# A change to a kernel

A Trainium2 kernel in raw Bass. Each change is traced through the code before it is run; then its result is given, and at the end why.

## The inputs

The reference program's inputs, by name, type and shape:

~~~text
x: float32 [16, 256, 256]
ctx_1024: float32 [16, 256, 256]
mask_BxS2_bk0: bool [16, 256]
L0_attn_ln1_w: float32 [256]
L0_attn_ln1_b: float32 [256]
L0_attn_q_w: float32 [256, 256]
L0_attn_q_b: float32 [256]
L0_attn_k_w: float32 [256, 256]
L0_attn_k_b: float32 [256]
L0_attn_v_w: float32 [256, 256]
L0_attn_v_b: float32 [256]
L0_attn_o_w: float32 [256, 256]
L0_attn_o_b: float32 [256]
L0_attn_ln2_w: float32 [256]
L0_attn_ln2_b: float32 [256]
L0_attn_fc_w: float32 [1024, 256]
L0_attn_fc_b: float32 [1024]
L0_attn_proj_w: float32 [256, 1024]
L0_attn_proj_b: float32 [256]
L0_xattn_Wq: float32 [256, 256]
L0_xattn_bq: float32 [256]
L0_xattn_Wk: float32 [256, 256]
L0_xattn_bk: float32 [256]
L0_xattn_Wv: float32 [256, 256]
L0_xattn_bv: float32 [256]
L0_xattn_Wo: float32 [256, 256]
L0_xattn_bo: float32 [256]
L0_ffn_ew: float32 [6, 3]
L0_ffn_act_w: float32 [6]
L0_ffn_We: float32 [20, 256, 256]
L0_ffn_be: float32 [20, 256]
L0_ffn_Wq: float32 [6, 256, 256]
L0_ffn_Wk: float32 [6, 256, 256]
L0_ffn_Wv: float32 [6, 256, 256]
L0_ffn_Wo: float32 [6, 256, 256]
L0_ffn_ln_g: float32 [256]
L0_ffn_ln_b: float32 [256]
L1_attn_Wq: float32 [256, 256]
L1_attn_Wv: float32 [256, 256]
L1_attn_q_norm_w: float32 [16, 16]
L1_attn_v_norm_w: float32 [16, 16]
L1_xattn_Wq: float32 [256, 256]
L1_xattn_bq: float32 [256]
L1_xattn_Wkv: float32 [512, 256]
L1_xattn_bkv: float32 [512]
L1_xattn_qn_w: float32 [16]
L1_xattn_qn_b: float32 [16]
L1_xattn_kn_w: float32 [16]
L1_xattn_kn_b: float32 [16]
L1_xattn_Wo: float32 [256, 256]
L1_xattn_bo: float32 [256]
L1_ffn_w_freq_real: float32 [256, 256]
L1_ffn_w_freq_imag: float32 [256, 256]
L1_ffn_bias: float32 [256]
~~~

## The kernel

This version passes the check below. Parts that the changes do not touch are left out, as marked.

~~~python
from contextlib import ExitStack
import numpy as np
import concourse.bass as bass
from concourse import mybir
F32 = mybir.dt.float32
BF16 = mybir.dt.bfloat16
U8 = mybir.dt.uint8
ALU = mybir.AluOpType
ACT = mybir.ActivationFunctionType
AX = mybir.AxisListType.X
P = 128
NB = 16
S = 256
D = 256
NS = 3
NC = D // P
NH = 16
DH = D // NH
FH = 8
NODES = 6
MAX_PREV = 5
WINDOW = 64
SPAN = P + WINDOW
MASKED = -1e30
EXP_SET = "natural_log_exp_and_others"
GELU_SET = "gelu_and_others"
def cell_plan():
    plan, first = [], 0
    for c in range(NODES):
        n = min(c + 1, MAX_PREV)
        plan.append(((first + n - 1, first, first + n // 2), (c - 1, c - n, c - n + n // 2)))
        first += n
    return plan
CELL = cell_plan()
W_LOADED = (["a_q", "a_k", "a_v", "a_o"] + [f"fc{j}" for j in range(4)] + [f"proj{j}" for j in range(4)]
            + ["x_q", "x_k", "x_v", "x_o"]
            + [f"{n}{c}" for c in range(NODES) for n in ("eq", "co")]
            + ["r_q", "r_v", "y_q", "y_k", "y_v", "y_o"])
W_GROUPS = {"a": (0, 4), "f": (4, 12), "x": (12, 16), "c": (16, 28), "y": (28, 34)}
W_COMPUTED = [f"{n}{c}" for c in range(NODES) for n in ("cq", "ck", "cv")] + ["fourier"]
WSLOT = {n: i for i, n in enumerate(W_LOADED + W_COMPUTED)}
W_SETUP = ["wr", "wi", "cos", "sin", "nsin"] + [f"{n}{c}" for c in range(NODES)
                                                for n in ("eqT", "ekT", "evT", "wq", "wk", "wv")]
NODE_LOADS = ("eqT", "wq", "ekT", "wk", "evT", "wv")
COLS = (["ln1_w", "ln1_b", "ln2_w", "ln2_b"] + [f"fc_b{j}" for j in range(4)] + ["x_bq", "x_bk", "x_bv"]
        + [f"{n}{c}" for c in range(NODES) for n in ("bq", "bk", "bv")]
        + ["r_vw", "r_qw", "y_qw", "y_qb", "y_kw", "y_kb", "y_bv"])
CSLOT = {n: i for i, n in enumerate(COLS)}
ROWS = ["a_qb", "a_kb", "a_vb", "a_ob", "proj_b", "x_bo", "ln_g", "ln_b", "y_bq", "y_bk", "y_bo", "f_b", "n5_b"]
RSLOT = {n: i for i, n in enumerate(ROWS)}
SLOTS = 10
X, CT, XT = 0, 1, 2
RAW, AGAIN, Z = 6, 7, 7
A_QKV, ELU, MIX, BIG1, BIG2 = (3, 4, 5), (6, 7), 6, (7, 8), (9, 2)
X1, Z2, HIDDEN = 4, 5, 6
X_K, X_V, X_Q = (3, 5), (6, 7), 8
HOME = {-1: XT, 0: 1, 1: 5, 2: 7, 3: 5, 4: XT, 5: 9}
C_K, C_V, C_Q = 3, 6, 8
SQUARES, R_Q, R_QT, R_V, STATE, R_OUT = (4, 7), 8, (4, 7), (6, 3), 8, 9
Y_K, Y_K_SQ, Y_KT, MASKS = 5, 7, (4, 7), 8
Y_Q, Y_Q_SQ, Y_QT, Y_V = 9, 5, (1, 5), (6, 3)
CTX = 9
NMT = {"x": 4, "c": 4, "y": 8}
OUT = 7
PIECES = 16
PH = NC * NH // PIECES
PT0 = NS * SLOTS
SETUP0 = 2 * SLOTS
SSLOT = {f"{n}{c}": SETUP0 + 6 * (c % 3) + j for c in range(NODES) for j, n in enumerate(NODE_LOADS)}
SSLOT.update({n: SETUP0 + j for j, n in enumerate(W_SETUP[:5] + ["arT", "aiT"])})
BANKS, PAIRS, HALVES, LONG = 8, 4, 2, 3
SINGLE = range(4, BANKS)
def quad(n):
    if n < 4:
        return "x", None, n // 2, n % 2
    if n < 16:
        return "c", (n - 4) // 2, (n - 4) % 2, None
    return "y", None, (n - 16) // 2, n % 2
def setup_steps():
    steps = []
    def do(engine, op, a, us, *needs, takes=(), frees=()):
        steps.append((engine, op, a, us, needs, takes, frees))
        return engine, op, a
    def folded(op, a, us, engine, out_us, *needs, also=()):
        p = do("PE", op, a, us, *needs, takes=("misc",))
        return do(engine, op, a, out_us, p, *also, frees=((p, 0),))
    w, node, cb, last, scale = {}, {}, [], {}, []
    w["a"] = do("SP", "w", "a", 3.2)
    def fold(c):
        node[c] = do("SP", "node", c, 4.8, *last.get(c - 3, ()))
        for j, n in enumerate("qkv"):
            folded("fold", (n, c), 1.8, "ACT" if j % 2 else "DVE", 0.6, node[c])
        cb.append(folded("cb", c, 1.2, "DVE", 0.2, node[c]))
        last[c] = tuple(("PE", "fold", (n, c)) for n in "qkv") + (("PE", "cb", c),)
    for c in range(3):
        fold(c)
    w["f"] = do("SP", "w", "f", 6.4)
    w["x"] = do("SP", "w", "x", 3.2)
    for c in range(3, NODES):
        fold(c)
    w["c"] = do("SP", "w", "c", 9.6)
    for c in range(NODES):
        scale.append(do("POOL", "scale", c, 2.1, w["c"]))
    w["y"] = do("SP", "w", "y", 4.8)
    folded("nb", 0, 2.0, "DVE", 0.7, *scale, *cb)
    folded("ob", 0, 1.75, "DVE", 0.8, w["x"], w["y"])
    folded("n5", 0, 0.9, "DVE", 0.4, scale[5], cb[5])
    for n in ("y_q", "y_k"):
        do("DVE", "centre", n, 2.5, w["y"])
    four = do("SP", "fourier", 0, 4.0, *last[3], *last[4])
# ... lines 111 to 113 left out
def entry_steps():
    steps = []
    def do(engine, op, a, us, *needs, takes=(), frees=()):
        steps.append((engine, op, a, us, needs, takes, frees))
        return engine, op, a
    def through(op, a, us, engine, out_us, *needs, also=()):
        p = do("PE", op, a, us, *needs, takes=("misc",))
        return do(engine, op, a, out_us, p, *also, frees=((p, 0),))
    def layer_norm(n, ready, *also):
        st = do("DVE", "ln_st", n, 0.95, ready)
        r = do("ACT", "ln_r", n, 0.5, st)
        return do("DVE", "ln_n", n, 0.6 if n != 5 else 1.2, r, *also)
    load = do("SP", "load", 0, 2.6)
    kept = do("DVE", "kept", 0, 0.6, load)
    ctx_t = through("ctx_t", 0, 0.44, "ACT", 0.48, load)
    z = layer_norm(1, load)
    z_t = through("z_t", 0, 0.44, "ACT", 0.72, z)
    raw = [through("a_qkv", a, 1.75, "DVE", 0.66, z_t, ("PE", "ctx_t", 0), ("SP", "w", "a"), also=(ctx_t,))
           for a in range(3)]
    elu = []
    for a in range(2):
# ... lines 135 to 148 left out
    a_o = through("a_o", 0, 1.75, "DVE", 0.66, o_t, also=(xa,))
    xx = do("POOL", "x+x1", 0, 2.2, a_o)
    z2 = layer_norm(2, a_o)
    z2_t = through("z2_t", 0, 0.44, "ACT", 0.72, z2)
    p = do("PE", "fc", 0, 7.0, z2_t, ("SP", "w", "f"), takes=("score", "score"))
    gelu = do("ACT", "fc", 0, 4.2, p, frees=((p, 0), (p, 1)))
    down = through("down", 0, 7.0, "DVE", 0.66, gelu, also=(xx,))
    clear = do("POOL", "clear", 0, 1.1, ("PE", "down", 0))
    x = layer_norm(3, down)
    x_t = through("x_t", 0, 0.44, "ACT", 0.48, x)
    x_k = through("x_k", 0, 1.75, "ACT", 1.45, ctx_t, ("PE", "z2_t", 0), ("SP", "w", "x"))
    x_v = through("x_v", 0, 1.75, "ACT", 0.6, clear)
    x_q = through("x_q", 0, 1.75, "ACT", 0.72, x_t)
    xb = do("POOL", "x+x_bo", 0, 1.1, x_t, ("DVE", "ob", 0))
# ... lines 163 to 184 left out
    x_o = through("x_o", 0, 1.75, "DVE", 0.66, done[1], done[3], also=(xb,))
    x = layer_norm(4, x_o)
    node = {-1: through("c_t", 0, 0.44, "ACT", 0.48, x)}
    xl = do("POOL", "x+ln_b", 0, 1.1, node[-1])
    ck, cv = {}, {}
    def keys(c):
        ck[c] = through("ck", c, 1.75, "ACT", 0.72, node[CELL[c][1][1]], ("ACT", "fold", ("k", c)),
                        ("DVE", "cb", c), *((st_done[2 * c + 3],) if c else ()))
    def values(c):
        cv[c] = through("cv", c, 1.75, "ACT", 0.5, node[CELL[c][1][2]], ("DVE", "fold", ("v", c)),
                        *((("PE", "pv", 2 * c + 3),) if c else ()))
# ... lines 196 to 217 left out
        node[c] = do("ACT" if c < NODES - 1 else "DVE", "co", c, 0.72, co, *((("PE", "cv", 4),) if c == 3 else ()),
                     ("DVE", "nb" if c < NODES - 1 else "n5", 0), frees=((eq, 0),))
# ... lines 220 to 222 left out
    r_t = through("r_t", 0, 0.44, "ACT", 0.48, x)
    scaled = []
    sums = []
    for a in range(2):
        p = do("PE", "r_qv", a, 1.75, r_t, ("SP", "w", "y"), takes=("misc",))
        sq = do("ACT", "r_qv", a, 0.48, p, y_k)
        sums.append(do("DVE", "r_ss", a, 0.6, sq))
        r = do("ACT", "r_ss", a, 0.5, sums[a])
# ... lines 231 to 243 left out
    y_k = through("y_k_t", 0, 0.44, "DVE", 1.3, y_k, ("PE", "rpv", 1), also=(mb,))
    x = layer_norm(7, r_o)
    y_t = through("y_t", 0, 0.44, "ACT", 0.48, x)
    y_q = through("y_q", 0, 1.75, "DVE", 0.66, y_t, ("DVE", "centre", "y_q"))
    y_q = do("ACT", "y_q", 0, 0.48, y_q, ("PE", "y_k_t", 0))
    y_q = do("DVE", "y_qs", 0, 0.6, y_q)
    y_q = do("ACT", "y_qs", 0, 0.5, y_q)
    y_q = do("DVE", "y_qn", 0, 0.65, y_q)
    y_v = through("y_v", 0, 1.75, "ACT", 0.6, out[1])
    y_q = through("y_q_t", 0, 0.44, "ACT", 1.45, y_q, ("PE", "y_v", 0))
    yb = do("POOL", "x+y_bo", 0, 1.1, y_t)
    done = [heads(n, y_q, y_k, y_v) for n in range(16, 20)]
    y_o = through("y_o", 0, 1.75, "DVE", 0.66, done[1], done[3], also=(yb,))
# ... lines 257 to 263 left out
def program_plan():
    setup = setup_steps()
    steps = setup + entry_steps()
    place = {t[:3]: n for n, t in enumerate(steps)}
    after, left, freed_by = [[] for _ in steps], [0] * len(steps), [[] for _ in steps]
    for n, (_, _, _, _, needs, _, frees) in enumerate(steps):
# ... lines 270 to 276 left out
    first, last = place["SP", "load", 0], place["DVE", "ln_n", 9]
# ... lines 278 to 301 left out
    def mark(kind, u, is_free):
        if kind == "half":
            half[u] = is_free
        elif kind == "score":
            bank[2 * u] = bank[2 * u + 1] = is_free
        else:
            bank[u] = is_free
            long_held[0] += 0 if kind != "ctx" else -1 if is_free else 1
    held = {}
    waiting, plan, idle = {}, {}, {}
    for e in ("SP", "PE", "DVE", "ACT", "POOL"):
        waiting[e], plan[e], idle[e] = [], [], True
    events = [(0.0, 0, i, first) for i in range(2)] + [(0.0, 0, -1, n) for n in range(len(setup)) if not left[n]]
    while events:
        now = min(events)[0]
        for event in sorted(ev for ev in events if ev[0] <= now):
            _, what, i, n = event
            events.remove(event)
            if what == 0:
                waiting[steps[n][0]].append((i, -tail[n], n))
            elif what == 1:
                idle[i] = True
            else:
                mark(i, n, True)
        for e in waiting:
            blocked = set()
            for i, t, n in sorted(waiting[e], key=lambda w: (0.5 if w[0] < 0 else w[0], w[1], w[2])):
                if not idle[e]:
                    break
                _, op, a, us, _, takes, _ = steps[n]
# ... lines 332 to 339 left out
                held[i, n] = units
                waiting[e].remove((i, t, n))
                plan[e].append((i, op, a, [u for _, u in units]))
                idle[e] = False
                events.append((now + us, 1, e, 0))
                end = now + us + (0.26 if e == "PE" else 0.1)
                events += [(end, 2) + held[i, m][j] for m, j in freed_by[n]]
# ... lines 347 to 349 left out
                        if not missing[j, m]:
                            events.append((end, 0, j, m))
                if n == cleared:
                    events += [(end, 0, j, first) for j in range(2, NS)]
                if n == last and i + NS < NB:
                    events.append((end, 0, i + NS, first))
    assert sum(map(len, plan.values())) == len(setup) + NB * (len(steps) - len(setup))
    return plan
PLAN = program_plan()
class Dry:
    def _self(self, *a, **k):
        return self
# ... lines 362 to 364 left out
class Signal:
    def __init__(self, sem, step=1):
        self.sem, self.step, self.n = sem, step, 0
def build(nc, x, ctx_in, mask, w_all, w_setup, cols, rows, ew, act_w, out):
    ctx = ExitStack()
    with ctx:
        def sb(name, shape, dt=F32):
            return ctx.enter_context(nc.sbuf_tensor(name, shape, dt))
        def signal(name, step=1):
            return Signal(ctx.enter_context(nc.semaphore(name)), step)
        W = sb("weights", [P, len(WSLOT), NC, D])
        work = sb("work", [P, NS * SLOTS + 8, NC * D])
        col = sb("col", [P, NC, len(COLS)])
        row = sb("row", [P, len(ROWS), D])
# ... lines 379 to 395 left out
        cb = sb("cb", [P, 3, NODES, NC])
        nb = sb("nb", [P, NODES, NC])
# ... lines 398 to 406 left out
        pair = [ctx.enter_context(nc.psum_tensor(f"banks{u}", [P, 2, 512], F32)) for u in range(PAIRS)]
# ... lines 408 to 414 left out
        setup_pe = signal("s_setup_product")
        setup_vec = signal("s_setup_vector")
        setup_act = signal("s_setup_scalar")
        setup_pool = signal("s_setup_gpsimd")
        in_w = {g: signal(f"s_loaded_weights_{g}", 16) for g in W_GROUPS}
        in_vec = signal("s_loaded_vectors", 16)
        in_fourier = signal("s_loaded_fourier", 16)
        in_node = [signal(f"s_loaded_node{c}", 16) for c in range(NODES)]
        evicted = [signal(f"s_evicted{u}") for u in range(len(unit))]
# ... lines 424 to 428 left out
        in_ctx = [signal(f"s_loaded_ctx{s}", 16) for s in range(NS)]
        in_mask = [signal(f"s_loaded_mask{s}", 16) for s in range(NS)]
        stored = [signal(f"s_stored{s}", 16) for s in range(NS)]
        signals = ([setup_pe, setup_vec, setup_act, setup_pool, in_vec, in_fourier] + list(in_w.values()) + in_node + evicted
                   + pe + vec + act + pool + in_x + in_ctx + in_mask + stored)
        counted, home, half_of, before = {}, {}, {}, {}
        def tell(sig, *key):
            sig.n += sig.step
            counted[key] = (sig.sem, sig.n)
            return sig.sem, sig.step
        def when(*key):
            return counted.get(key, (None, 1))
        def at(*key):
            return unit[home.get(key, 0)]
        def freed(*key):
            return evicted[home.get(key, 0)].sem, 1
        def wslot(name):
            return W[:, WSLOT[name], :, :]
        def wflat(name):
            return W[:, WSLOT[name], :, :].rearrange("p c n -> p (c n)")
        def sslot(name):
            return work[:, SSLOT[name], :].rearrange("p (c n) -> p c n", c=NC)
        def c_(name, c):
            return col[:, c, CSLOT[name]:CSLOT[name] + 1]
        def cpair(name):
            return col[:, :, CSLOT[name]]
        def r1(name):
            return row[:, RSLOT[name], :]
        def r_(name):
            return row[:, RSLOT[name], :].unsqueeze(1).broadcast_to([P, NC, D])
        def slot(s, i):
            return work[:, s * SLOTS + i, :].rearrange("p (c n) -> p c n", c=NC)
        def flat(s, i, n=1):
            return work[:, s * SLOTS + i:s * SLOTS + i + n, :].rearrange("p a n -> p (a n)")
        def by_head(s, i):
            return slot(s, i).rearrange("p c (h d) -> p (c h) d", d=DH)
        def parity(t, par):
            return t.rearrange("p c (j w d) -> p (c j) w d", w=2, d=DH)[:, :, par, :]
        def hstat(s, j):
            return small[s]["head"][:, j].rearrange("p c h -> p (c h)")
        def halves(t):
            return t[:, :].rearrange("p (c n) -> p c n", c=NC)
        def of_entry(dram, i):
            return dram[i].rearrange("(c p) n -> p c n", p=P)
        def pt(half, g, n=1):
            return work[:, PT0 + 4 * half + g:PT0 + 4 * half + g + n, :]
        def nmax(s, n, part=0):
            return small[s]["nmx"][:, n % 2].rearrange("p c (g r) -> p g c r", r=32)[:, :, :, part]
        def upper(t):
            return t.bitcast(BF16).rearrange("p (n h) -> p n h", h=2)[:, :, 1]
        def nmax_upper(s, n, part):
            return small[s]["nmx"].bitcast(BF16)[:, n % 2].rearrange("p c (g r h) -> p g c r h", r=32, h=2)[:, :, :, part, 1]
        def stored_nmax(s, n):
            return slot(s, NMT[quad(n)[0]])[:, n % 2, :]
        def queries(kind, kc):
            return slice(kc * WINDOW, kc * WINDOW + SPAN) if kind == "x" else slice(0, S)
        def operands(s, n):
            kind, c, f, par = quad(n)
            if kind == "x":
                return slot(s, X_Q), slot(s, X_K[par]), slot(s, X_V[par])
            if kind == "c":
                return slot(s, C_Q), slot(s, C_K), slot(s, C_V)
            return slot(s, Y_QT[par]), slot(s, Y_KT[par]), slot(s, Y_V[par])
        def ctx_out(s, n):
            kind, c, f, par = quad(n)
            return slot(s, CTX)[:, f, :]
        def mix_views(s, p):
            c, h = p // (PIECES // NC), (p % (PIECES // NC)) * PH
            q = slot(s, A_QKV[0])[:, c, :].rearrange("p (h d) -> p h d", d=DH)[:, h:h + PH, :]
            k = slot(s, A_QKV[1])[:, c, :].rearrange("p (h d) -> p h d", d=DH)
            v = slot(s, A_QKV[2])[:, c, :].rearrange("p (h d) -> p d h", d=DH)
            mix = slot(s, MIX)[:, c, :].rearrange("p (h g) -> p h g", g=NH)[:, h:h + PH, :]
            big1 = flat(s, BIG1[p % 2]).rearrange("p (h g d) -> p h g d", g=NH, d=DH)
            big2 = flat(s, BIG2[p % 2]).rearrange("p (h g d) -> p h g d", g=NH, d=DH)
            return q, k, v, mix, big1, big2
        LN = {1: (X, Z, 0), 2: (X1, Z2, 0), 3: (X, X, 0), 4: (X, X, 0), 5: (HOME[5], HOME[5], 1),
              6: (X, X, 0), 7: (X, X, 0), 8: (X, X, 0), 9: (X, OUT, 0)}
        LN_READY = {1: ("x",), 2: ("a_o",), 3: ("down",), 4: ("x_o",), 5: ("node", 5), 6: ("ln_n", 5),
                    7: ("r_o",), 8: ("y_o",), 9: ("f",)}
        FOURIER = (("arT", (("wr", "cos"), ("wi", "sin")), 1.0), ("aiT", (("wi", "cos"), ("wr", "nsin")), 1.0),
                   ("fourier", (("arT", "cos"), ("aiT", "nsin")), 1.0 / D))
        def tensor(e):
# ... lines 511 to 513 left out
            def once(*key):
                if key not in met:
                    met.add(key)
                    e.wait_ge(*when(*key))
            uses, holder, halves_used, picked = [0] * len(unit), [None] * BANKS, [None] * HALVES, []
            def take(kind, *key):
                u = picked.pop(0)
                for b in (2 * u, 2 * u + 1) if kind == "score" else (u,):
                    if holder[b] and (b % 2 == 0 or kind != "score" or holder[b] != holder[b - 1]):
                        e.wait_ge(evicted[holder[b][0]].sem, holder[b][1])
                uses[u] += 1
                for b in (2 * u, 2 * u + 1) if kind == "score" else (u,):
                    holder[b] = (u, uses[u])
                counted[key], home[key] = (evicted[u].sem, uses[u]), u
                return unit[u]
            def book(i, n):
                half = picked.pop(0)
                half_of[i, n], before[i, n] = half, halves_used[half]
                halves_used[half] = (i, n)
            def transposes(b, src):
                for f in range(NC):
                    for c in range(NC):
                        ins = e.transpose(b[:, f * 256 + c * P:f * 256 + c * P + P],
                                          src[:, c, f * P:f * P + P], ident[:, :])
                return ins
            def tokens(b, w, xin, start=True, stop=True, closed=True):
                for m in range(NC):
                    for k in range(NC):
                        ins = e.matmul(b[:, m * 256:m * 256 + 256], xin[:, k, m * P:m * P + P],
                                       wslot(w)[:, k, :], start=(k == 0 and (m == 0 or closed)) if start else False,
                                       stop=(k == NC - 1 and (m == NC - 1 or closed)) if stop else False)
                return ins
            def features(b, w, xin, start=True, stop=True, closed=True):
                for m in range(NC):
                    for k in range(NC):
                        ins = e.matmul(b[:, m * 256:m * 256 + 256], wslot(w)[:, k, m * P:m * P + P],
                                       xin[:, k, :], start=(k == 0 and (m == 0 or closed)) if start else False,
                                       stop=(k == NC - 1 and (m == NC - 1 or closed)) if stop else False)
                return ins
            def banded(b, count):
                for j in range(count):
                    e.matmul(b[j // 2][:, j % 2, :].rearrange("p (c n) -> p c n", c=NC)[:, :, 0:SPAN], ident_bf[:, :],
                             band[:, :, :], start=True, stop=False)
            def product(b, pairs):
                for m in range(NC):
                    k = 0
                    for left, right in pairs:
                        for kc in range(NC):
                            ins = e.matmul(b[:, m * 256:m * 256 + 256], sslot(left)[:, kc, m * P:m * P + P],
                                           sslot(right)[:, kc, :], start=(k == 0), stop=(k == NC * len(pairs) - 1))
                            k += 1
                return ins
            for i, op, a, units in PLAN["PE"]:
# ... lines 567 to 584 left out
                elif op == "nb":
                    b = take("misc", "nb")
                    for c in range(NODES):
                        once("scaled", c)
                        once("cb", c)
                        for m in range(NC):
                            for k in range(NC):
                                ins = e.matmul(b[:, c * NC + m:c * NC + m + 1],
                                               wslot(f"co{c}")[:, k, m * P:m * P + P], cb[:, 2, c, k:k + 1],
                                               start=(k == 0), stop=(k == NC - 1))
                    ins.then_inc(*tell(setup_pe, "nb mm"))
                elif op == "ob":
                    once("weights", "x")
                    once("weights", "y")
                    once("vectors")
                    b = take("misc", "ob")
                    for j, (w, bias) in enumerate((("x_o", "x_bv"), ("y_o", "y_bv"))):
                        for k in range(NC):
                            ins = e.matmul(b[:, j * D:j * D + D], c_(bias, k).broadcast_to([P, P]), wslot(w)[:, k, :],
                                           start=(k == 0), stop=(k == NC - 1))
                    ins.then_inc(*tell(setup_pe, "ob mm"))
                elif op == "n5":
                    once("scaled", NODES - 1)
# ... lines 608 to 625 left out
                elif op == "z_t":
                    e.wait_ge(*when("ln_n", 1, i))
                    transposes(take("misc", "z_t", i), slot(s, Z)).then_inc(*tell(pe[s], "z_t mm", i))
                elif op == "a_qkv":
                    if a == 0:
                        e.wait_ge(*when("z_t", i))
                    once("weights", "a")
                    tokens(take("misc", "a_qkv", a, i), ("a_q", "a_k", "a_v")[a], slot(s, XT)).then_inc(
                        *tell(pe[s], "a_qkv mm", a, i))
                elif op == "o_t":
                    e.wait_ge(*when("mixed", i))
                    transposes(take("misc", "o_t", i), slot(s, A_QKV[0])).then_inc(*tell(pe[s], "o_t mm", i))
                elif op == "a_o":
                    e.wait_ge(*when("o_t", i))
                    tokens(take("misc", "a_o", i), "a_o", slot(s, XT)).then_inc(*tell(pe[s], "a_o mm", i))
                elif op == "z2_t":
                    e.wait_ge(*when("ln_n", 2, i))
                    transposes(take("misc", "z2_t", i), slot(s, Z2)).then_inc(*tell(pe[s], "z2_t mm", i))
                elif op == "fc":
                    e.wait_ge(*when("z2_t", i))
                    once("weights", "f")
                    for j in range(4):
                        if j % 2 == 0:
                            b = take("score", "gelu", j // 2, i)
                        features(b[:, j % 2, :], f"fc{j}", slot(s, XT)).then_inc(*tell(pe[s], "fc mm", j, i))
                elif op == "down":
                    e.wait_ge(*when("gelu", 1, i))
                    e.wait_ge(*when("gelu", 0, i))
                    b = take("misc", "down", i)
                    hid = flat(s, HIDDEN, 4).rearrange("p (m n) -> p m n", n=S)
                    for c in range(NC):
                        for k in range(8):
                            ins = e.matmul(b[:, c * 256:c * 256 + 256], hid[:, k, c * P:c * P + P],
                                           wslot(f"proj{k // 2}")[:, k % 2, :], start=(k == 0), stop=(k == 7))
                    ins.then_inc(*tell(pe[s], "down mm", i))
                elif op == "x_k":
                    e.wait_ge(*when("ctx_t", i))
                    once("weights", "x")
                    features(take("misc", "x_k", i), "x_k", slot(s, CT)).then_inc(*tell(pe[s], "x_k mm", i))
                elif op == "x_v":
                    e.wait_ge(*when("cleared", i))
                    once("weights", "x")
                    tokens(take("misc", "x_v", i), "x_v", slot(s, CT)).then_inc(*tell(pe[s], "x_v mm", i))
                elif op == "x_t":
                    e.wait_ge(*when("ln_n", 3, i))
                    transposes(take("misc", "x_t", i), slot(s, X)).then_inc(*tell(pe[s], "x_t mm", i))
                elif op == "x_q":
                    e.wait_ge(*when("x_t", i))
                    features(take("misc", "x_q", i), "x_q", slot(s, XT)).then_inc(*tell(pe[s], "x_q mm", i))
                elif op == "s":
                    kind, c, f, par = quad(a)
                    q, k, v = operands(s, a)
                    if a == 0:
                        e.wait_ge(*when("x_q", i))
                        e.wait_ge(*when("x_k", i))
                    elif a == 16:
                        e.wait_ge(*when("y_q_t", i))
# ... lines 683 to 757 left out
                elif op == "x_o":
                    e.wait_ge(*when("norm", 1, i))
                    e.wait_ge(*when("norm", 3, i))
                    tokens(take("misc", "x_o", i), "x_o", slot(s, CTX)).then_inc(*tell(pe[s], "x_o mm", i))
                elif op == "c_t":
                    e.wait_ge(*when("ln_n", 4, i))
                    transposes(take("misc", "node", -1, i), slot(s, X)).then_inc(*tell(pe[s], "node mm", -1, i))
# ... lines 765 to 790 left out
                elif op == "r_t":
                    e.wait_ge(*when("ln_n", 6, i))
                    transposes(take("misc", "r_t", i), slot(s, X)).then_inc(*tell(pe[s], "r_t mm", i))
                elif op == "r_qv":
                    if a == 0:
                        e.wait_ge(*when("r_t", i))
                    once("weights", "y")
                    tokens(take("misc", "r_qv", a, i), ("r_q", "r_v")[a], slot(s, XT)).then_inc(
                        *tell(pe[s], "r_qv mm", a, i))
                elif op == "r_q_t":
                    e.wait_ge(*when("r_qv", 0, i))
                    transposes(take("misc", "r_q_t", i), slot(s, R_Q)).then_inc(*tell(pe[s], "r_q_t mm", i))
                elif op == "r_state":
                    e.wait_ge(*when("r_qv", 1, i))
                    b = take("misc", "r_state", i)
                    for f in range(NC):
# ... lines 807 to 911 left out
            def once(*key):
                if key not in met:
                    met.add(key)
                    e.wait_ge(*when(*key))
# ... lines 916 to 925 left out
                    e.tensor_tensor(cb[:, :, a, :], at("cb", a)[:, 0:3 * NC].rearrange("p (i b) -> p i b", i=3),
                                    ews[:, a, :].unsqueeze(2).broadcast_to([P, 3, NC]), ALU.mult).then_inc(
                        *freed("cb", a))
# ... lines 929 to 937 left out
                        ins = e.tensor_tensor(r1(n), r1(n), at("ob")[:, j * D:j * D + D], ALU.add)
# ... lines 939 to 1001 left out
                    e.tensor_tensor(slot(s, A_QKV[a]), halves(at("a_qkv", a, i)), r_(("a_qb", "a_kb", "a_vb")[a]),
                                    ALU.add).then_inc(*freed("a_qkv", a, i))
# ... lines 1004 to 1031 left out
                    e.tensor_tensor(flat(s, X1), flat(s, X1), at("a_o", i)[:, :], ALU.add).then_inc(
                        *freed("a_o", i))
# ... lines 1034 to 1063 left out
                    e.tensor_tensor(slot(s, HOME[a]), halves(at("node", a, i)), r_("n5_b"), ALU.add).then_inc(
                        *freed("node", a, i))
# ... lines 1066 to 1133 left out
            def use(name):
                if table[0] != name:
                    e.preload_act_table_set(name)
                    table[0] = name
# ... lines 1138 to 1141 left out
            def once(*key):
                if key not in met:
                    met.add(key)
                    e.wait_ge(*when(*key))
            def affine(src, dst, w, bias):
                for c in range(NC):
                    ins = e.activation(dst[:, c, :], halves(src)[:, c, :], ACT.Identity,
                                       scale=w(c) if w else 1.0, bias=bias(c) if bias else 0.0)
                return ins
            def rstd(s, var, lnv, out_, e_, scale, *key):
                use(EXP_SET)
                e.activation(lnv, var, ACT.Ln, bias=eps[:, e_:e_ + 1], scale=scale).then_inc(
                    *tell(act[s], "log variance", *key))
                e.wait_ge(*when("log variance", *key))
                return e.activation(out_, lnv, ACT.Exp, scale=-0.5)
# ... lines 1157 to 1359 left out
            def once(*key):
                if key not in met:
                    met.add(key)
                    e.wait_ge(*when(*key))
# ... lines 1364 to 1419 left out
        def sync(e):
            def operand(name, sig, *key):
                e.dma_start(sslot(name), w_setup[W_SETUP.index(name)].rearrange("(c p) n -> p c n", p=P)).then_inc(
                    *tell(sig, *key))
            for c in range(NC):
                e.dma_start(col[:, c, :], cols[c * P:(c + 1) * P, :]).then_inc(*tell(in_vec, "vectors"))
            e.dma_start(ewb[:, :], ew.partition_broadcast(P)).then_inc(*tell(in_vec, "vectors"))
            e.dma_start(actb[:, :], act_w.partition_broadcast(P)).then_inc(*tell(in_vec, "vectors"))
            e.dma_start(row[:, :, :].rearrange("p r n -> p (r n)"), rows.partition_broadcast(P)).then_inc(
                *tell(in_vec, "vectors"))
            for i, op, a, _ in PLAN["SP"]:
                s = i % NS
                if op == "w":
                    first, last = W_GROUPS[a]
                    e.dma_start(W[:, first:last, :, :].rearrange("p i c n -> p (i c) n"),
                                w_all[first * D:last * D, :].rearrange("(i p) n -> p i n", p=P)).then_inc(
                        *tell(in_w[a], "weights", a))
                elif op == "node":
                    if a >= 3:
                        for n in "qkv":
                            e.wait_ge(*when("fold mm", n, a - 3))
                        e.wait_ge(*when("cb mm", a - 3))
                    for n in NODE_LOADS:
                        operand(f"{n}{a}", in_node[a], "node operands", a)
                elif op == "fourier":
                    for c in (3, 4):
                        for n in "qkv":
                            e.wait_ge(*when("fold mm", n, c))
                        e.wait_ge(*when("cb mm", c))
                    for n in W_SETUP[:5]:
                        operand(n, in_fourier, "fourier operands")
                elif op == "load":
                    if i == 2:
                        e.wait_ge(*when("four mm", 2))
                    if i >= NS:
                        e.wait_ge(*when("ln_n", 9, i - NS))
                        e.wait_ge(*when("f mm", i - NS))
                    e.dma_start(slot(s, X), of_entry(x, i)).then_inc(*tell(in_x[s], "x", i))
                    e.dma_start(slot(s, RAW), of_entry(ctx_in, i)).then_inc(*tell(in_ctx[s], "ctx", i))
# ... lines 1459 to 1478 left out
def kernel(**inputs):
# ... lines 1480 to 1489 left out
    col = {"ln1_w": a["L0_attn_ln1_w"], "ln1_b": a["L0_attn_ln1_b"], "ln2_w": a["L0_attn_ln2_w"],
           "ln2_b": a["L0_attn_ln2_b"], "x_bq": a["L0_xattn_bq"], "x_bk": a["L0_xattn_bk"], "x_bv": a["L0_xattn_bv"],
           "r_vw": a["L1_attn_v_norm_w"].reshape(D), "r_qw": a["L1_attn_q_norm_w"].reshape(D), "y_qw": np.tile(a["L1_xattn_qn_w"], NH),
           "y_qb": np.tile(a["L1_xattn_qn_b"], NH), "y_kw": np.tile(a["L1_xattn_kn_w"], NH),
           "y_kb": np.tile(a["L1_xattn_kn_b"], NH), "y_bv": bkv[D:]}
# ... lines 1495 to 1498 left out
    for c, ((eq, ek, ev), _) in enumerate(CELL):
# ... lines 1500 to 1517 left out
    for name, v in arrays.items():
        v = np.ascontiguousarray(v)
        given[f"in_{name}"] = v
        args.append(nc.dram_tensor(f"in_{name}", v.shape, mybir.dt.from_np(v.dtype), kind="ExternalInput").ap())
    args.append(nc.dram_tensor("out_0", (NB, S, D), F32, kind="ExternalOutput").ap())
# ... lines 1523 to 1526 left out
~~~

## The check

Each version is built for the chip and then run in the instruction-level simulator with its race detector on. The run must end, and the outputs must be finite and agree with the reference within bounds. A version can fail by a data race, a semaphore race, a deadlock, NaN or inf, wrong values, a read of memory that it has not written, or a refusal by the build. The simulator fills memory that was never written with NaN and refuses most reads of bytes that still belong to an earlier tile.

## Change 1, to the kernel above

~~~diff
--- before.py
+++ after.py
@@ -12,7 +12,7 @@
 NB = 16
 S = 256
 D = 256
-NS = 3
+NS = 4
 NC = D // P
 NH = 16
 DH = D // NH
@@ -33,12 +33,18 @@
     return plan
 CELL = cell_plan()
 W_LOADED = (["a_q", "a_k", "a_v", "a_o"] + [f"fc{j}" for j in range(4)] + [f"proj{j}" for j in range(4)]
-            + ["x_q", "x_k", "x_v", "x_o"]
+            + ["x_q", "x_k", "x_v", "x_o", "r_q", "r_v"]
             + [f"{n}{c}" for c in range(NODES) for n in ("eq", "co")]
-            + ["r_q", "r_v", "y_q", "y_k", "y_v", "y_o"])
-W_GROUPS = {"a": (0, 4), "f": (4, 12), "x": (12, 16), "c": (16, 28), "y": (28, 34)}
+            + ["y_q", "y_k", "y_v", "y_o"])
+STREAMED = W_LOADED[:18]
+RING = 5
+W_GROUPS = {"c": (18, 30), "y": (30, 34)}
 W_COMPUTED = [f"{n}{c}" for c in range(NODES) for n in ("cq", "ck", "cv")] + ["fourier"]
-WSLOT = {n: i for i, n in enumerate(W_LOADED + W_COMPUTED)}
+WSLOT = {n: RING + i for i, n in enumerate(W_LOADED[18:] + W_COMPUTED)}
+USED_BY = {("a_qkv", 0): ("a_q",), ("a_qkv", 1): ("a_k",), ("a_qkv", 2): ("a_v",), ("a_o", 0): ("a_o",),
+           ("fc", 0): tuple(f"fc{j}" for j in range(4)), ("down", 0): tuple(f"proj{j}" for j in range(4)),
+           ("x_q", 0): ("x_q",), ("x_k", 0): ("x_k",), ("x_v", 0): ("x_v",), ("x_o", 0): ("x_o",), ("ob", 0): ("x_o",),
+           ("r_qv", 0): ("r_q",), ("r_qv", 1): ("r_v",)}
 W_SETUP = ["wr", "wi", "cos", "sin", "nsin"] + [f"{n}{c}" for c in range(NODES)
                                                 for n in ("eqT", "ekT", "evT", "wq", "wk", "wv")]
 NODE_LOADS = ("eqT", "wq", "ekT", "wk", "evT", "wv")
@@ -65,10 +71,10 @@
 PIECES = 16
 PH = NC * NH // PIECES
 PT0 = NS * SLOTS
-SETUP0 = 2 * SLOTS
+SETUP0 = (NS - 1) * SLOTS
 SSLOT = {f"{n}{c}": SETUP0 + 6 * (c % 3) + j for c in range(NODES) for j, n in enumerate(NODE_LOADS)}
 SSLOT.update({n: SETUP0 + j for j, n in enumerate(W_SETUP[:5] + ["arT", "aiT"])})
-BANKS, PAIRS, HALVES, LONG = 8, 4, 2, 3
+BANKS, PAIRS, HALVES, LONG = 8, 4, 2, 2
 SINGLE = range(4, BANKS)
 def quad(n):
     if n < 4:
@@ -85,26 +91,23 @@
         p = do("PE", op, a, us, *needs, takes=("misc",))
         return do(engine, op, a, out_us, p, *also, frees=((p, 0),))
     w, node, cb, last, scale = {}, {}, [], {}, []
-    w["a"] = do("SP", "w", "a", 3.2)
     def fold(c):
         node[c] = do("SP", "node", c, 4.8, *last.get(c - 3, ()))
         for j, n in enumerate("qkv"):
             folded("fold", (n, c), 1.8, "ACT" if j % 2 else "DVE", 0.6, node[c])
-        cb.append(folded("cb", c, 1.2, "DVE", 0.2, node[c]))
+        cb.append(folded("cb", c, 4.8, "DVE", 0.2, node[c]))
         last[c] = tuple(("PE", "fold", (n, c)) for n in "qkv") + (("PE", "cb", c),)
     for c in range(3):
         fold(c)
-    w["f"] = do("SP", "w", "f", 6.4)
-    w["x"] = do("SP", "w", "x", 3.2)
     for c in range(3, NODES):
         fold(c)
     w["c"] = do("SP", "w", "c", 9.6)
     for c in range(NODES):
         scale.append(do("POOL", "scale", c, 2.1, w["c"]))
     w["y"] = do("SP", "w", "y", 4.8)
-    folded("nb", 0, 2.0, "DVE", 0.7, *scale, *cb)
-    folded("ob", 0, 1.75, "DVE", 0.8, w["x"], w["y"])
-    folded("n5", 0, 0.9, "DVE", 0.4, scale[5], cb[5])
+    folded("nb", 0, 10.4, "DVE", 0.7, *scale, *cb)
+    folded("ob", 0, 3.8, "DVE", 0.8, w["y"])
+    folded("n5", 0, 1.2, "DVE", 0.4, scale[5], cb[5])
     for n in ("y_q", "y_k"):
         do("DVE", "centre", n, 2.5, w["y"])
     four = do("SP", "fourier", 0, 4.0, *last[3], *last[4])
@@ -128,7 +131,7 @@
     ctx_t = through("ctx_t", 0, 0.44, "ACT", 0.48, load)
     z = layer_norm(1, load)
     z_t = through("z_t", 0, 0.44, "ACT", 0.72, z)
-    raw = [through("a_qkv", a, 1.75, "DVE", 0.66, z_t, ("PE", "ctx_t", 0), ("SP", "w", "a"), also=(ctx_t,))
+    raw = [through("a_qkv", a, 1.75, "DVE", 0.66, z_t, ("PE", "ctx_t", 0), also=(ctx_t,))
            for a in range(3)]
     elu = []
     for a in range(2):
@@ -150,13 +153,13 @@
     xx = do("POOL", "x+x1", 0, 2.2, a_o)
     z2 = layer_norm(2, a_o)
     z2_t = through("z2_t", 0, 0.44, "ACT", 0.72, z2)
-    p = do("PE", "fc", 0, 7.0, z2_t, ("SP", "w", "f"), takes=("score", "score"))
+    p = do("PE", "fc", 0, 7.0, z2_t, takes=("score", "score"))
     gelu = do("ACT", "fc", 0, 4.2, p, frees=((p, 0), (p, 1)))
     down = through("down", 0, 7.0, "DVE", 0.66, gelu, also=(xx,))
     clear = do("POOL", "clear", 0, 1.1, ("PE", "down", 0))
     x = layer_norm(3, down)
     x_t = through("x_t", 0, 0.44, "ACT", 0.48, x)
-    x_k = through("x_k", 0, 1.75, "ACT", 1.45, ctx_t, ("PE", "z2_t", 0), ("SP", "w", "x"))
+    x_k = through("x_k", 0, 1.75, "ACT", 1.45, ctx_t, ("PE", "z2_t", 0))
     x_v = through("x_v", 0, 1.75, "ACT", 0.6, clear)
     x_q = through("x_q", 0, 1.75, "ACT", 0.72, x_t)
     xb = do("POOL", "x+x_bo", 0, 1.1, x_t, ("DVE", "ob", 0))
@@ -224,7 +227,7 @@
     scaled = []
     sums = []
     for a in range(2):
-        p = do("PE", "r_qv", a, 1.75, r_t, ("SP", "w", "y"), takes=("misc",))
+        p = do("PE", "r_qv", a, 1.75, r_t, takes=("misc",))
         sq = do("ACT", "r_qv", a, 0.48, p, y_k)
         sums.append(do("DVE", "r_ss", a, 0.6, sq))
         r = do("ACT", "r_ss", a, 0.5, sums[a])
@@ -308,10 +311,10 @@
             bank[u] = is_free
             long_held[0] += 0 if kind != "ctx" else -1 if is_free else 1
     held = {}
-    waiting, plan, idle = {}, {}, {}
+    waiting, plan, idle, started, used = {}, {}, {}, {}, []
     for e in ("SP", "PE", "DVE", "ACT", "POOL"):
-        waiting[e], plan[e], idle[e] = [], [], True
-    events = [(0.0, 0, i, first) for i in range(2)] + [(0.0, 0, -1, n) for n in range(len(setup)) if not left[n]]
+        waiting[e], plan[e], idle[e], started[e] = [], [], True, []
+    events = [(0.0, 0, i, first) for i in range(NS - 1)] + [(0.0, 0, -1, n) for n in range(len(setup)) if not left[n]]
     while events:
         now = min(events)[0]
         for event in sorted(ev for ev in events if ev[0] <= now):
@@ -325,7 +328,7 @@
                 mark(i, n, True)
         for e in waiting:
             blocked = set()
-            for i, t, n in sorted(waiting[e], key=lambda w: (0.5 if w[0] < 0 else w[0], w[1], w[2])):
+            for i, t, n in sorted(waiting[e], key=lambda w: ((2.5 if e == "SP" else 1.5) if w[0] < 0 else w[0], w[1], w[2])):
                 if not idle[e]:
                     break
                 _, op, a, us, _, takes, _ = steps[n]
@@ -340,6 +343,10 @@
                 held[i, n] = units
                 waiting[e].remove((i, t, n))
                 plan[e].append((i, op, a, [u for _, u in units]))
+                started[e].append(now)
+                if e == "PE":
+                    names = USED_BY.get((op, a), ())
+                    used += [(w, i, now + us * (j + 1) / len(names)) for j, w in enumerate(names)]
                 idle[e] = False
                 events.append((now + us, 1, e, 0))
                 end = now + us + (0.26 if e == "PE" else 0.1)
@@ -350,12 +357,18 @@
                         if not missing[j, m]:
                             events.append((end, 0, j, m))
                 if n == cleared:
-                    events += [(end, 0, j, first) for j in range(2, NS)]
+                    events.append((end, 0, NS - 1, first))
                 if n == last and i + NS < NB:
                     events.append((end, 0, i + NS, first))
     assert sum(map(len, plan.values())) == len(setup) + NB * (len(steps) - len(setup))
-    return plan
-PLAN = program_plan()
+    ring, loads = {}, []
+    for k, (w, i, t) in enumerate(used):
+        ring[w, i] = k % RING, used[k - RING][:2] if k >= RING else None
+        loads.append((used[k - RING][2] if k >= RING else 0.01, 1, (i, "stream", w, [])))
+    plan["SP"] = [step for _, _, step in sorted([(t, 0, step) for t, step in zip(started["SP"], plan["SP"])] + loads,
+                                                key=lambda v: v[:2])]
+    return plan, ring
+PLAN, STREAM = program_plan()
 class Dry:
     def _self(self, *a, **k):
         return self
@@ -372,7 +385,7 @@
             return ctx.enter_context(nc.sbuf_tensor(name, shape, dt))
         def signal(name, step=1):
             return Signal(ctx.enter_context(nc.semaphore(name)), step)
-        W = sb("weights", [P, len(WSLOT), NC, D])
+        W = sb("weights", [P, RING + len(WSLOT), NC, D])
         work = sb("work", [P, NS * SLOTS + 8, NC * D])
         col = sb("col", [P, NC, len(COLS)])
         row = sb("row", [P, len(ROWS), D])
@@ -417,6 +430,7 @@
         setup_act = signal("s_setup_scalar")
         setup_pool = signal("s_setup_gpsimd")
         in_w = {g: signal(f"s_loaded_weights_{g}", 16) for g in W_GROUPS}
+        in_ring = [signal(f"s_streamed_weights{r}", 16) for r in range(RING)]
         in_vec = signal("s_loaded_vectors", 16)
         in_fourier = signal("s_loaded_fourier", 16)
         in_node = [signal(f"s_loaded_node{c}", 16) for c in range(NODES)]
@@ -429,9 +443,9 @@
         in_ctx = [signal(f"s_loaded_ctx{s}", 16) for s in range(NS)]
         in_mask = [signal(f"s_loaded_mask{s}", 16) for s in range(NS)]
         stored = [signal(f"s_stored{s}", 16) for s in range(NS)]
-        signals = ([setup_pe, setup_vec, setup_act, setup_pool, in_vec, in_fourier] + list(in_w.values()) + in_node + evicted
+        signals = ([setup_pe, setup_vec, setup_act, setup_pool, in_vec, in_fourier] + list(in_w.values()) + in_ring + in_node + evicted
                    + pe + vec + act + pool + in_x + in_ctx + in_mask + stored)
-        counted, home, half_of, before = {}, {}, {}, {}
+        counted, home, half_of, before, streamed_to = {}, {}, {}, {}, {}
         def tell(sig, *key):
             sig.n += sig.step
             counted[key] = (sig.sem, sig.n)
@@ -443,7 +457,7 @@
         def freed(*key):
             return evicted[home.get(key, 0)].sem, 1
         def wslot(name):
-            return W[:, WSLOT[name], :, :]
+            return W[:, WSLOT[name] if name in WSLOT else streamed_to.get(name, 0), :, :]
         def wflat(name):
             return W[:, WSLOT[name], :, :].rearrange("p c n -> p (c n)")
         def sslot(name):
@@ -515,6 +529,10 @@
                 if key not in met:
                     met.add(key)
                     e.wait_ge(*when(*key))
+            def arrived(*names):
+                for w in names:
+                    e.wait_ge(*when("streamed", w, i))
+                    streamed_to[w] = STREAM[w, i][0]
             uses, holder, halves_used, picked = [0] * len(unit), [None] * BANKS, [None] * HALVES, []
             def take(kind, *key):
                 u = picked.pop(0)
@@ -594,7 +612,7 @@
                                                start=(k == 0), stop=(k == NC - 1))
                     ins.then_inc(*tell(setup_pe, "nb mm"))
                 elif op == "ob":
-                    once("weights", "x")
+                    arrived("x_o")
                     once("weights", "y")
                     once("vectors")
                     b = take("misc", "ob")
@@ -629,28 +647,31 @@
                 elif op == "a_qkv":
                     if a == 0:
                         e.wait_ge(*when("z_t", i))
-                    once("weights", "a")
-                    tokens(take("misc", "a_qkv", a, i), ("a_q", "a_k", "a_v")[a], slot(s, XT)).then_inc(
+                    w = ("a_q", "a_k", "a_v")[a]
+                    arrived(w)
+                    tokens(take("misc", "a_qkv", a, i), w, slot(s, XT)).then_inc(
                         *tell(pe[s], "a_qkv mm", a, i))
                 elif op == "o_t":
                     e.wait_ge(*when("mixed", i))
                     transposes(take("misc", "o_t", i), slot(s, A_QKV[0])).then_inc(*tell(pe[s], "o_t mm", i))
                 elif op == "a_o":
                     e.wait_ge(*when("o_t", i))
+                    arrived("a_o")
                     tokens(take("misc", "a_o", i), "a_o", slot(s, XT)).then_inc(*tell(pe[s], "a_o mm", i))
                 elif op == "z2_t":
                     e.wait_ge(*when("ln_n", 2, i))
                     transposes(take("misc", "z2_t", i), slot(s, Z2)).then_inc(*tell(pe[s], "z2_t mm", i))
                 elif op == "fc":
                     e.wait_ge(*when("z2_t", i))
-                    once("weights", "f")
                     for j in range(4):
                         if j % 2 == 0:
                             b = take("score", "gelu", j // 2, i)
+                        arrived(f"fc{j}")
                         features(b[:, j % 2, :], f"fc{j}", slot(s, XT)).then_inc(*tell(pe[s], "fc mm", j, i))
                 elif op == "down":
                     e.wait_ge(*when("gelu", 1, i))
                     e.wait_ge(*when("gelu", 0, i))
+                    arrived("proj0", "proj1", "proj2", "proj3")
                     b = take("misc", "down", i)
                     hid = flat(s, HIDDEN, 4).rearrange("p (m n) -> p m n", n=S)
                     for c in range(NC):
@@ -660,17 +681,18 @@
                     ins.then_inc(*tell(pe[s], "down mm", i))
                 elif op == "x_k":
                     e.wait_ge(*when("ctx_t", i))
-                    once("weights", "x")
+                    arrived("x_k")
                     features(take("misc", "x_k", i), "x_k", slot(s, CT)).then_inc(*tell(pe[s], "x_k mm", i))
                 elif op == "x_v":
                     e.wait_ge(*when("cleared", i))
-                    once("weights", "x")
+                    arrived("x_v")
                     tokens(take("misc", "x_v", i), "x_v", slot(s, CT)).then_inc(*tell(pe[s], "x_v mm", i))
                 elif op == "x_t":
                     e.wait_ge(*when("ln_n", 3, i))
                     transposes(take("misc", "x_t", i), slot(s, X)).then_inc(*tell(pe[s], "x_t mm", i))
                 elif op == "x_q":
                     e.wait_ge(*when("x_t", i))
+                    arrived("x_q")
                     features(take("misc", "x_q", i), "x_q", slot(s, XT)).then_inc(*tell(pe[s], "x_q mm", i))
                 elif op == "s":
                     kind, c, f, par = quad(a)
@@ -758,6 +780,7 @@
                 elif op == "x_o":
                     e.wait_ge(*when("norm", 1, i))
                     e.wait_ge(*when("norm", 3, i))
+                    arrived("x_o")
                     tokens(take("misc", "x_o", i), "x_o", slot(s, CTX)).then_inc(*tell(pe[s], "x_o mm", i))
                 elif op == "c_t":
                     e.wait_ge(*when("ln_n", 4, i))
@@ -794,8 +817,9 @@
                 elif op == "r_qv":
                     if a == 0:
                         e.wait_ge(*when("r_t", i))
-                    once("weights", "y")
-                    tokens(take("misc", "r_qv", a, i), ("r_q", "r_v")[a], slot(s, XT)).then_inc(
+                    w = ("r_q", "r_v")[a]
+                    arrived(w)
+                    tokens(take("misc", "r_qv", a, i), w, slot(s, XT)).then_inc(
                         *tell(pe[s], "r_qv mm", a, i))
                 elif op == "r_q_t":
                     e.wait_ge(*when("r_qv", 0, i))
@@ -1421,6 +1445,16 @@
             def operand(name, sig, *key):
                 e.dma_start(sslot(name), w_setup[W_SETUP.index(name)].rearrange("(c p) n -> p c n", p=P)).then_inc(
                     *tell(sig, *key))
+            def used_by(w, i):
+                if w == "x_o" and i < 0:
+                    return ("ob mm",)
+                if w in ("a_q", "a_k", "a_v"):
+                    return "a_qkv mm", ("a_q", "a_k", "a_v").index(w), i
+                if w in ("r_q", "r_v"):
+                    return "r_qv mm", ("r_q", "r_v").index(w), i
+                if w[:2] == "fc":
+                    return "fc mm", int(w[2]), i
+                return ("down mm" if w[:4] == "proj" else f"{w} mm"), i
             for c in range(NC):
                 e.dma_start(col[:, c, :], cols[c * P:(c + 1) * P, :]).then_inc(*tell(in_vec, "vectors"))
             e.dma_start(ewb[:, :], ew.partition_broadcast(P)).then_inc(*tell(in_vec, "vectors"))
@@ -1434,6 +1468,13 @@
                     e.dma_start(W[:, first:last, :, :].rearrange("p i c n -> p (i c) n"),
                                 w_all[first * D:last * D, :].rearrange("(i p) n -> p i n", p=P)).then_inc(
                         *tell(in_w[a], "weights", a))
+                elif op == "stream":
+                    r, earlier = STREAM[a, i]
+                    if earlier:
+                        e.wait_ge(*when(*used_by(*earlier)))
+                    row0 = W_LOADED.index(a) * D
+                    e.dma_start(W[:, r, :, :], w_all[row0:row0 + D, :].rearrange("(c p) n -> p c n", p=P)).then_inc(
+                        *tell(in_ring[r], "streamed", a, i))
                 elif op == "node":
                     if a >= 3:
                         for n in "qkv":
@@ -1449,7 +1490,7 @@
                     for n in W_SETUP[:5]:
                         operand(n, in_fourier, "fourier operands")
                 elif op == "load":
-                    if i == 2:
+                    if i == NS - 1:
                         e.wait_ge(*when("four mm", 2))
                     if i >= NS:
                         e.wait_ge(*when("ln_n", 9, i - NS))
~~~

### Trace

1. The diff, hunk by hunk.
 - `NS = 4`: four work groups, and per-slot semaphores and small buffers.
 - Weight tables: `r_q`, `r_v` move to index 16 and 17; `STREAMED` is the first 18; `RING = 5`; `W_GROUPS` keeps c and y; `WSLOT` starts at 5 and covers `W_LOADED[18:] + W_COMPUTED`; `USED_BY` is new.
 - `SETUP0 = (NS - 1) * SLOTS`, `LONG = 2`.
 - Setup and entry steps: a, f and x loads go, times change, and needs on those loads (and on y for `r_qv`) go.
 - Planner: `NS - 1` initial entries, priorities 2.5/1.5, start times, ring assignment, merge of "stream" steps into SP.
 - Build: W holds `RING + len(WSLOT)` slots; `in_ring` semaphores; `streamed_to`; `wslot` falls back to it.
 - PE: `arrived` replaces `once("weights", ...)` in ob, a_qkv, fc, x_k, x_v, r_qv; it is added in a_o, down, x_q, x_o.
 - SP: `used_by`, the "stream" branch, and the `i == NS - 1` wait.

2. Space. W was 34+18+1 = 53 slots of 2*256*4 = 2048 bytes, or 108,544 bytes. `W_LOADED[18:]` has 12+4 = 16 names, so `WSLOT` has 16+19 = 35 and W has 40 slots, or 81,920 bytes. `work` grows from 38 to 48 slots, 77,824 to 98,304 bytes. These two fall by 6,144 bytes together. The per-slot small buffers are left out, so no total can be formed.

3. Work indices. `SETUP0` = 30; setup node operands use 30 to 47, and `work` has 48 rows. `SSLOT` tops at 30+6*2+5 = 47, in range. Rows 40 to 47 are the `pt` rows and rows 30 to 39 are entry slot 3. Does entry 3 load over live operands? `if i == NS - 1: e.wait_ge(*when("four mm", 2))` holds that load for i = 3, and entries 0 to 2 use rows 0 to 29. This closes for the load; the use of the `pt` rows is in omitted lines.

4. Ring reuse. Uses 0 to 4 take slots 0 to 4 with `earlier` None. Use 5 takes slot 0 and waits for the semaphore of use 0. With entry 0 first, uses 0 to 2 are a_q, a_k, a_v; `used_by` maps a_q to `("a_qkv mm", 0, 0)`, which `tell(pe[s], "a_qkv mm", a, i)` counts. fc maps to `"fc mm", j, i`, counted per j. All four proj names map to `"down mm"`, counted on the last matmul. x_o with i = -1 maps to `("ob mm",)`, counted in ob. Matmul completion is in program order by the Trainium skill's TensorE page, so the count on the last matmul covers its group.

5. Could two ring loads share a semaphore in flight? `in_ring[r]` goes 16, 32, 48. Load 2 on a ring slot issues only after the PE finished using load 1, and the PE had waited for 16 before that use. The Trainium skill's DMA page warns of two transfers in flight on one semaphore; here there is one per slot. A middle trip, use 40 on slot 0, waits on use 35 in the same way.

6. Does `wslot` hand PE the right ring slot? `arrived(w)` sets `streamed_to[w] = STREAM[w, i][0]` just before the operands are formed. In `down` four names are held together; consecutive uses occupy four different slots of five. ob's `x_o` with i = -1 was entered in `used` under that i. This holds.

7. Do the loads that stay put the weights where `wslot` reads them? `WSLOT = {n: RING + i ...}` gives eq0 = 5, co0 = 6, up to co5 = 16; y_q, y_k, y_v, y_o = 17, 18, 19, 20; cq0, ck0, cv0 = 21, 22, 23; cq3 = 30, ck3 = 31, cv3 = 32, cq4 = 33; cv5 = 38; fourier = 39.

 The SP branch for "w" is unchanged: `first, last = W_GROUPS[a]` and then `e.dma_start(W[:, first:last, :, :]...`, with source `w_all[first * D:last * D, :]`. For c this is W slots 18 to 29; for y it is slots 30 to 33. The source rows are right (18 is eq0 in the new `W_LOADED`), but the destination used to coincide with `WSLOT` and now is 13 slots too high. eq0 lands in slot 18, co0 in 19, and y_q in slot 30.

8. Who else could write slots 5 to 17? The stream writes `W[:, r, :, :]` with r = `k % RING`, 0 to 4. The computed names start at 21. The c and y loads start at 18. The "scale" step and "centre" step update already loaded weights; their bodies are in omitted lines. The printed uses are clear: `nb` reads `wslot(f"co{c}")` after `once("scaled", c)`, with co0 in slot 6, and no load reaches slot 6. An in-place scale of co0 would itself read slot 6 first. `y_q` at slot 17 is likewise unfilled, and `eq{c}` at 5, 7, ..., 15. So the first reader of those slots gets bytes that nothing wrote. W is one fresh `sbuf_tensor`, so the simulator's fill there is NaN.

9. Collisions on slots 18 to 33. The c load covers y_k, y_v, y_o and the folds of nodes 0 to 2 (21 to 29); the y load covers 30 to 33, the folds of node 3 and cq4. Is the load ordered against the DVE and ACT evictions that write the folds? The SP waits printed for node 5 are `fold mm` and `cb mm` of node 2, counted on PE, not on the evictions. Stream waits on later PE work may order some of them through bank reuse (`e.wait_ge(evicted[...])` in `take`). Whether every eviction is covered depends on the plan, whose lines are partly left out. A data race is therefore possible, while the missing write in step 8 holds on every schedule. Even where ordered, the folded weights are replaced with raw ones, and ob reads slot 20 holding eq1's neighbour co0 or eq1 data instead of y_o.

10. Remaining places. `row0 = W_LOADED.index(a) * D` selects the right DRAM rows for streamed names. Streams are merged into SP by planned times, with 0.01 for the first five and the earlier use's finish for the rest, so each waits on PE work that the plan put before it; no cycle shows in the printed lines. The merge's other inputs in the planner are partly left out. `LONG` falls to 2, used in omitted picking code.

11. Weighing. The ring itself traces clean. The certain fault is the resident loads: `W_GROUPS` still doubles as destination slots although `WSLOT` moved to 5. The scale and nb steps, and centre for y_q, read W slots 6, 8, ..., 17 that no instruction has filled. A race between the misplaced loads and fold evictions could be reported earlier, and NaN is how the unwritten bytes would show. The forecast is a failure by a read of never-written memory, with a race or a NaN report as the nearest alternatives.

Verdict before the run: it reads memory that it has not written, or goes out of bounds (chance of passing: 3 in 100).

### Result

The version read memory that it had not written, or went out of bounds.

~~~text
RuntimeError: Attempt to read data for sbuf tensor weights (id: 6) accessed memory that's uninitialized
~~~

## Trying a fix

Steps 7 and 8 found it: the uninitialized bytes of tensor `weights` fit slots 5 to 20, which `WSLOT` names while `W[:, first:last, :, :]` fills 18 to 33. The repair must start the destination at `WSLOT[W_LOADED[first]]`; the DRAM rows need the old `first`.

~~~diff
--- before.py
+++ after.py
@@ -1466,5 +1466,6 @@
                 if op == "w":
                     first, last = W_GROUPS[a]
-                    e.dma_start(W[:, first:last, :, :].rearrange("p i c n -> p (i c) n"),
+                    base = WSLOT[W_LOADED[first]]
+                    e.dma_start(W[:, base:base + last - first, :, :].rearrange("p i c n -> p (i c) n"),
                                 w_all[first * D:last * D, :].rearrange("(i p) n -> p i n", p=P)).then_inc(
                         *tell(in_w[a], "weights", a))
~~~

The c load now fills slots 5 to 16 and the y load 17 to 20, exactly what `wslot` and `wflat` read, clear of ring slots 0 to 4 and computed slots 21 to 39. No count, transfer or space total changes. The remaining risk is a race or deadlock that the first fault hid, in the setup rows shared with the `pt` rows or in the merged SP order; the printed waits give no sign of one, so a pass is likely. Chance of passing: 77 in 100.

The patched version passed the check.

The run confirms that the destination shift is enough for the check, though the patched version was not run on a chip. It cures the fault, adds no wait, gives up nothing of the change, and the printed code shows no other place to mend. The cause's "uninitialized bytes" that "fit slots 5 to 20" is too wide: slots 18 to 20 were filled, with `eq0`, `co0` and `eq1`, so only 5 to 17 stayed unwritten.

## Why change 1 failed

The deciding rule, that a version can fail by a read of memory that it has not written, comes from the check. Before the change, `WSLOT` numbered all of `W_LOADED` from 0, so one index range served both the rows of `w_all` and the slots of `W`. By the code a chip would be harmed: it would compute with whatever slots 5 to 17 hold (not run).

The trace in hindsight. The forecast was right. Step 7 decided it, by comparing `W_GROUPS` with the new `WSLOT`; step 8 found nothing filling slots 5 to 17. Which reader was refused first is not shown; the in-place scale step is likely, but its body is left out.

Step 9 is inexact in "holding eq1's neighbour co0 or eq1 data": the c load puts `co0` in 19 and `eq1` in 20, so only `eq1` is meant for slot 20. Step 11 is false in "NaN is how the unwritten bytes would show": the run raised an uninitialized read.

Step 4's first uses and step 9's possible race rest on left-out planner lines. That race is absent from the patched version, whose c and y loads end at slot 20, below the folds at 21. Its pass also settles, for the simulator, the doubts left in steps 2, 3 and 10.

To carry over. When a change renumbers where weights live, check every bulk load that uses one index range for both the DRAM rows and the SBUF slots, comparing its destination with the slot table the readers use.
